# A change to a kernel

A Trainium2 kernel in raw Bass. Each change is traced through the code before it is run; then its result is given, and at the end why.

## The inputs

From the reference program:

~~~python
kernel_name = 'mk_gnn_preln_d4_gnn_r8_d6c7aa'
~~~

The reference program's inputs, by name, type and shape:

~~~text
x: float32 [1250, 512]
src: int32 [21250]
dst: int32 [21250]
edge_type_4: int32 [21250]
edge_type_8: int32 [21250]
edge_weight: float32 [21250]
L0_gnn_W: float32 [512, 512]
L0_gnn_a: float32 [1024, 1]
L0_gnn_base_w: float32 [512, 512]
L0_gnn_spline_w: float32 [512, 512, 8]
L1_gnn_W: float32 [1024, 512]
L1_gnn_b: float32 [512]
L2_gnn_basis0: float32 [4, 512, 512]
L2_gnn_comp0: float32 [8, 4]
L2_gnn_bias0: float32 [512]
L2_gnn_loop0: float32 [512, 512]
L2_gnn_basis1: float32 [4, 512, 512]
L2_gnn_comp1: float32 [8, 4]
L2_gnn_bias1: float32 [512]
L2_gnn_loop1: float32 [512, 512]
L3_gnn_W: float32 [4, 512, 512]
L3_gnn_att_src: float32 [4, 8, 64]
L3_gnn_att_dst: float32 [4, 8, 64]
L3_gnn_bias: float32 [4, 512]
L3_gnn_sem_W1: float32 [512, 256]
L3_gnn_sem_b1: float32 [256]
L3_gnn_sem_W2: float32 [256, 1]
~~~

## The kernel

This version passes the check below. Parts that the changes do not touch are left out, as marked.

~~~python
import math
from contextlib import ExitStack
import concourse.bass as bass
from concourse import mybir
F32 = mybir.dt.float32
I32 = mybir.dt.int32
U32 = mybir.dt.uint32
BF16 = mybir.dt.bfloat16
ALU = mybir.AluOpType
ACT = mybir.ActivationFunctionType
AX = mybir.AxisListType
P = 128
N = 1250
D = 512
KC = D // P
T = -(-N // P)
NP = T * P
LAST = N - (T - 1) * P
E = 21250
EP, EC = 125, 170
R4, R8, BASES = 4, 8, 4
H, C = 8, 64
SEM_D = 256
NBA, NBB = T * R4, T
G = 8
PSLOTS = 4
def chunks(buckets):
    return -(-((E + buckets * (P - 1)) // P) // G) * G
NCA, NCB = chunks(NBA), chunks(NBB)
AW = D + H
# ... lines 31 to 33 left out
F = 4
# ... lines 35 to 38 left out
def wait_at_least(eng, sem, value):
    if not (isinstance(value, int) and value <= 0):
        eng.wait_ge(sem, value)
def peeled(eng, n, body):
    body(0)
    if n > 2:
        with eng.Fori(1, n - 1) as i:
            body(i)
    body(n - 1)
class Core:
    pass
def semaphore(m, nc, name):
# ... lines 51 to 58 left out
        self.eng, self.sem, self.base, self.k = eng, sem, 0, 0
# ... lines 60 to 63 left out
    def rounds(self, n, per, body, loop=peeled):
# ... lines 65 to 71 left out
def alone(eng, m):
    eng.sem_inc(m.gate, 1)
def offsets(nc, engine, places, c, n, last):
    _, values = nc.values_load_multi_w_load_instructions(
        places[0:1, bass.ds(c, n)], engines=(engine,), min_val=0, max_val=last,
        skip_runtime_bounds_check_because="the places are worked out from bucket numbers, which are bounded")
    return values
class Scatter:
    def __init__(self, m, nc, name, table):
        sem = lambda n: semaphore(m, nc, f"{name}_{n}")
        self.m, self.table = m, table
# ... lines 83 to 106 left out
def prepare(m, nc):
    ks = ExitStack()
    with ks:
        sem = lambda n: semaphore(m, nc, n)
        used = [0]
        def sb(rows, shape, d=F32):
# ... lines 113 to 144 left out
        def positions(v, turn, o):
# ... lines 146 to 148 left out
            cube = lambda a: a[:, 0:nb * EC].rearrange("p (b c) -> p b c", b=nb)
# ... lines 150 to 192 left out
        with nc.Block() as block:
# ... lines 194 to 208 left out
            def _(pool):
# ... lines 210 to 217 left out
                pool.memset(m.ident[:, :], 0.0).then_inc(made, 1)
# ... lines 219 to 225 left out
            def _(pe):
                pe.wait_ge(made, 8)
                bucket_ends(pe, 0, 1)
            @block.vector
            def _(v):
# ... lines 231 to 243 left out
                src, dst, ty4, ty8 = (ints[:, f, :] for f in range(4))
# ... lines 245 to 264 left out
def normalise_setup(m, v, ch, stats, mv, rstd, nbias, root_asked, root_done):
    for t in range(T):
        last = v.bn_stats(stats[:, t * 6:t * 6 + 6], m.x[:, t * D:(t + 1) * D])
    ch.link(last)
    for t in range(T):
        last = v.bn_aggr(mv[:, 2 * t:2 * t + 2], stats[:, 6 * t:6 * t + 6])
    ch.link(last)
    both = mv[:, :].rearrange("p (t k) -> p t k", k=2)
    v.tensor_scalar(rstd[:, :], both[:, :, 1], EPS, None, ALU.add).then_inc(root_asked, 1)
    v.wait_ge(root_done, 1)
    ch.link(v.reciprocal(rstd[:, :], rstd[:, :]))
# ... lines 276 to 282 stand in the diff
        outs.append(("small", *small))
    Q = 2 * len(outs)
    BANKS = 6
    engine = ["v" if outs[q % len(outs)][0] != "table" or q % 2 else "a" for q in range(Q)] if outs else []
# ... lines 287 to 289 left out
    SLOTS = 4
# ... lines 291 to 295 left out
    with ks:
        sb = lambda n, s, d=F32: ks.enter_context(nc.sbuf_tensor(f"{name}_{n}", s, d))
        sem = lambda n: semaphore(m, nc, f"{name}_{n}")
        stats = sb("stats", [P, T * 6])
        mv = sb("mv", [P, T * 2])
        rstd = sb("rstd", [P, T])
        nbias = sb("nbias", [P, T])
        root_asked, root_done, norm_set = sem("root_asked"), sem("root_done"), sem("norm_set")
        h_ready, turned, h_turned, multiplied = sem("h_ready"), sem("turned"), sem("h_turned"), sem("multiplied")
# ... lines 305 to 310 stand in the diff
        def leave(eng, who, i, b):
            for o, out in enumerate(outs):
                q = b * len(outs) + o
                if engine[q] != who:
                    continue
                eng.wait_ge(multiplied, i * Q + q + 1)
                bank = m.ps[:, 2 + q % BANKS, :]
                kind = out[0]
                if kind == "table":
                    qt = b * n_tab + o
                    wait_at_least(eng, stored[qt % SLOTS], (i * (QT // SLOTS) + qt // SLOTS) * 16)
                    if not isinstance(i, int):
                        alone(eng, m)
                    dst = m.stage[:, qt % SLOTS, :]
                    ins = eng.tensor_copy(dst, bank) if who == "v" else eng.activation(dst, bank, ACT.Copy)
                else:
                    if not isinstance(i, int):
                        alone(eng, m)
                    w = out[1].shape[2]
                    ins = eng.tensor_copy(out[2][:, bass.ds(tile(i, b) * w, w)], bank[:, 0:w])
                ins.then_inc(left[who], 1)
        with nc.Block() as block:
            @block.vector
            def _(v):
                ch = Chain(v, dve)
                normalise_setup(m, v, ch, stats, mv, rstd, nbias, root_asked, root_done)
                v.sem_inc(norm_set, 1)
                def copy_hT(t, b):
                    v.wait_ge(turned, t + 1)
                    wait_at_least(v, multiplied, (t - 1) * len(outs))
                    v.tensor_copy(m.hT[:, b, 0:KC, :].rearrange("p k n -> p (k n)"), m.ps[:, b, :])\
                     .then_inc(h_turned, 1)
                def pair(i):
                    for b in range(2):
                        t = tile(i, b)
                        if not (isinstance(t, int) and t == T - 1):
                            copy_hT(t + 1, 1 - b)
                        leave(v, "v", i, b)
                if outs:
                    copy_hT(0, 0)
                    peeled(v, T // 2, pair)
# ... lines 352 to 354 left out
            def _(a):
# ... lines 356 to 358 left out
                def rows(t, i, b):
                    if outs:
                        wait_at_least(a, turned, t - 1)
                    if h_table is not None:
                        wait_at_least(a, h_stored[b], i * 16)
                    if not isinstance(i, int):
                        alone(a, m)
                    a.activation(m.h[:, b, :], m.x[:, bass.ds(t * D, D)], ACT.Relu,
                                 bias=nbias[:, bass.ds(t, 1)], scale=rstd[:, bass.ds(t, 1)]).then_inc(h_ready, 1)
                def pair(i):
                    for b in range(2):
                        t = tile(i, b)
# ... lines 371 to 376 stand in the diff
            def _(pe):
# ... lines 378 to 383 stand in the diff
                def pair(i):
                    for b in range(2):
                        t = tile(i, b)
                        if not (isinstance(t, int) and t == T - 1):
                            turn(t + 1, 1 - b)
                        pe.wait_ge(h_turned, t + 1)
                        for o, out in enumerate(outs):
                            q = b * len(outs) + o
                            back, z = before(q, Q, BANKS)
                            if not (isinstance(i, int) and i < back):
                                e = engine[z]
                                pe.wait_ge(left[e], (i - back) * per_round[e] + rank[z] + 1)
# ... lines 396 to 399 left out
                            last.then_inc(multiplied, 1)
# ... lines 401 to 406 left out
            def _(sp):
                def pair(i):
                    for b in range(2):
# ... lines 410 to 413 left out
                        for o in range(n_tab):
                            q, qt = b * len(outs) + o, b * n_tab + o
                            e = engine[q]
                            sp.wait_ge(left[e], i * per_round[e] + rank[q] + 1)
                            sp.dma_start(outs[o][2][bass.ds(t * P, P), :], m.stage[:, qt % SLOTS, :])\
                              .then_inc(stored[qt % SLOTS], 16)
# ... lines 420 to 431 left out
                def _(pool):
                    beside(pool)
def target_values(m, nc, name, n_chunks, buckets, records, places, table, out, beside=None):
# ... lines 435 to 437 left out
    with ks:
        sb = lambda n, s, d=F32: ks.enter_context(nc.sbuf_tensor(f"{name}_{n}", s, d))
        sem = lambda n: semaphore(m, nc, f"{name}_{n}")
        HS = 4
# ... lines 442 to 446 left out
        ident = sb("ident", [P, P], BF16)
        rest = m.h[:, :, :].rearrange("p s d -> p (s d)")[:, 0:buckets * W2].rearrange("p (b f) -> p b f", f=W2)
        hot, turned, copied, valued, taken = (sem(n) for n in ("hot", "turned", "copied", "valued", "taken"))
        split, summed, whole = sem("split"), sem("summed"), sem("whole")
        dve = sem("dve")
        rounds = n_chunks // (HS * F)
        flat = parts[:, :, :, :].rearrange("p b s f -> p (b s f)")
        with nc.Block() as block:
# ... lines 455 to 487 left out
                def _(pool):
                    beside(pool)
# ... lines 490 to 496 left out
                def body(i):
                    for w in range(HS):
                        q, u = HS * i + w, w % 2
                        if not (isinstance(q, int) and q + 1 >= HS * rounds):
                            turn(q + 1, 1 - u)
                        a.wait_ge(valued, q + 1)
                        wait_at_least(a, whole, q - 1)
                        a.activation(drawn[:, u, :], m.ps[:, 2 + u, 0:F * W3], ACT.Copy).then_inc(taken, 1)
                peeled(a, rounds, body)
            @block.tensor
            def _(pe):
# ... lines 508 to 517 left out
                def body(i):
                    for w in range(HS):
                        q, u = HS * i + w, w % 2
                        at = offsets(nc, mybir.EngineType.PE, places, q * F, F, (buckets - 1) * H)
                        if not (isinstance(q, int) and q + 1 >= HS * rounds):
                            turn(q + 1, (w + 1) % HS)
                        pe.wait_ge(copied, q + 1)
                        wait_at_least(pe, taken, q - 1)
                        for f in range(F):
                            last = pe.matmul(m.ps[:, 2 + u, f * W3:(f + 1) * W3], flipped[:, u, f * P:(f + 1) * P],
                                             flat[:, bass.ds(at[f] * 6, W3)], start=True, stop=True)
                        last.then_inc(valued, 1)
# ... lines 530 to 532 left out
        self.m, self.index, self.table, self.ring, self.width = m, index, table, ring, width
        self.indexed = semaphore(m, nc, f"{name}_indexed")
        self.fetched = [semaphore(m, nc, f"{name}_fetched{g}") for g in range(G)]
    def feed(self, a, c, g):
        a.copy(self.m.ib[:, g:g + 1], self.index[:, bass.ds(c, 1)]).then_inc(self.indexed, 1)
    def fetch(self, pool, c, g):
        pool.wait_ge(self.indexed, c + 1)
        alone(pool, self.m)
        pool.indirect_dma_start(out=self.ring[:, g, 0:self.width], out_offset=None, in_=self.table,
                                in_offset=bass.IndirectOffsetOnAxis(ap=self.m.ib[:, g:g + 1], axis=0))\
            .then_inc(self.fetched[g], 16)
def look_up(m, nc, name, n_chunks, records, table, raw, tile_hot, out):
    W3 = 3 * T
    HS = 4
# ... lines 547 to 549 left out
        sem = lambda n: semaphore(m, nc, f"{name}_{n}")
# ... lines 551 to 553 left out
        ident = sb("ident", [P, P], BF16)
        rest = sb("rest", [P, T])
        hot, turned, copied, valued, drawn, split, dve = (
            sem(n) for n in ("hot", "turned", "copied", "valued", "drawn", "split", "dve"))
        rounds = n_chunks // (HS * F)
# ... lines 559 to 575 left out
                def body(i):
                    for w in range(HS):
                        q = HS * i + w
                        if not (isinstance(q, int) and q + HS >= HS * rounds):
                            v.wait_ge(turned, q + 1)
                            heat(q + HS, w)
# ... lines 582 to 599 left out
                def body(i):
                    for w in range(HS):
                        q, u = HS * i + w, w % 2
                        if not (isinstance(q, int) and q + 1 >= HS * rounds):
                            turn(q + 1, 1 - u)
                        a.wait_ge(valued, q + 1)
                        alone(a, m)
                        a.activation(raw[:, bass.ds(q * (F * W3), F * W3)], m.ps[:, 2 + u, 0:F * W3], ACT.Copy)\
                         .then_inc(drawn, 1)
# ... lines 609 to 620 left out
                def body(i):
                    for w in range(HS):
                        q, u = HS * i + w, w % 2
                        if not (isinstance(q, int) and q + 1 >= HS * rounds):
                            turn(q + 1, (w + 1) % HS)
                        pe.wait_ge(copied, q + 1)
                        wait_at_least(pe, drawn, q - 1)
                        for f in range(F):
                            last = pe.matmul(m.ps[:, 2 + u, f * W3:(f + 1) * W3], flipped[:, u, f * P:(f + 1) * P],
                                             parts[:, :, :].rearrange("p s t -> p (s t)"), start=True, stop=True)
                        last.then_inc(valued, 1)
                peeled(pe, rounds, body)
def segment_max_one(m, nc, name, n_chunks, buckets, records, logits, places, best):
    HS = 4
    ks = ExitStack()
    with ks:
        sb = lambda n, s, d=F32: ks.enter_context(nc.sbuf_tensor(f"{name}_{n}", s, d))
        sem = lambda n: semaphore(m, nc, f"{name}_{n}")
        other = m.rows[:, 0:HS, :]
        marked = m.rows[:, HS:2 * HS, :]
        chunk_best = sb("chunk_best", [P, HS, F])
        parted, squared, filled, turned, reduced, taken, dve = (
            sem(n) for n in ("parted", "squared", "filled", "turned", "reduced", "taken", "dve"))
        rounds = n_chunks // (HS * F)
        with nc.Block() as block:
            @block.gpsimd
            def _(pool):
                def body(i):
                    for w in range(HS):
                        q = HS * i + w
                        wait_at_least(pool, filled, q + 1 - HS)
                        if not isinstance(i, int):
                            alone(pool, m)
                        pool.tensor_tensor(other[:, w, :].rearrange("p (f n) -> p f n", f=F),
                                           m.lanes[:, :].unsqueeze(1).broadcast_to([P, F, P]),
                                           records[:, bass.ds(q * F, F), B_LANE:B_LANE + 1].broadcast_to([P, F, P]),
                                           op=ALU.subtract).then_inc(parted, 1)
                peeled(pool, rounds, body)
# ... lines 659 to 664 left out
                def body(i):
                    for w in range(HS):
                        q = HS * i + w
                        if not (isinstance(q, int) and q + 1 >= HS * rounds):
                            square(q + 1, (w + 1) % HS)
                        a.wait_ge(squared, q + 1)
                        wait_at_least(a, turned, q + 1 - HS)
                        alone(a, m)
                        for f in range(F):
                            last = a.activation(marked[:, w, f * P:(f + 1) * P], other[:, w, f * P:(f + 1) * P],
                                                ACT.Identity, scale=-BIG, bias=logits[:, bass.ds((q * F + f) * H, 1)])
                        last.then_inc(filled, 1)
                peeled(a, rounds, body)
            @block.vector
            def _(v):
                def body(i):
                    for w in range(HS):
                        q = HS * i + w
                        v.wait_ge(turned, q + 1)
                        v.tensor_reduce(chunk_best[:, w, :], m.ps[:, w, :].rearrange("p (f e) -> p f e", f=F),
                                        AX.X, ALU.max).then_inc(reduced, 1)
                        at = offsets(nc, mybir.EngineType.DVE, places, q * F, F, (buckets - 1) * H)
                        v.wait_ge(reduced, q + 1)
                        wait_at_least(v, taken, q)
                        for f in range(F):
                            b = best[:, f, bass.ds(at[f], 1)]
                            last = v.tensor_tensor(b, b, chunk_best[:, w, f:f + 1], op=ALU.max)
                        last.then_inc(taken, 1)
                peeled(v, rounds, body)
                v.wait_ge(taken, HS * rounds)
                ch = Chain(v, dve)
                for f in range(1, F):
                    ch.link(v.tensor_tensor(best[:, 0, :], best[:, 0, :], best[:, f, :], op=ALU.max))
            @block.tensor
            def _(pe):
                def body(i):
                    for w in range(HS):
                        q = HS * i + w
                        pe.wait_ge(filled, q + 1)
                        wait_at_least(pe, reduced, q + 1 - HS)
                        for f in range(F):
                            last = pe.transpose(m.ps[:, w, f * P:(f + 1) * P], marked[:, w, f * P:(f + 1) * P],
# ... lines 707 to 715 stand in the diff
        sem = lambda n: semaphore(m, nc, f"{name}_{n}")
        masks = sb("masks", [P, PSLOTS, P])
        marked = m.rows[:, :, :].rearrange("p g d -> p (g d)").rearrange("p (s w) -> p s w", s=PSLOTS)
        ring = sb("ring", [P, G, H])
# ... lines 720 to 776 stand in the diff
                        heads_of(g % PSLOTS, H - n, H).rearrange("p (h n) -> p h n", h=n),
                        masks[:, g % PSLOTS, :].unsqueeze(1).broadcast_to([P, n, P]),
                        ring[:, g, H - n:H].unsqueeze(2).broadcast_to([P, n, P]), op=ALU.add).then_inc(filled_v, 1)
# ... lines 780 to 819 stand in the diff
    width = AW if sums else D
    ks = ExitStack()
    with ks:
        sb = lambda n, s, d=F32: ks.enter_context(nc.sbuf_tensor(f"{name}_{n}", s, d))
        sem = lambda n: semaphore(m, nc, f"{name}_{n}")
        onehot = sb("onehot", [P, PSLOTS, P])
        msg = m.stage
        indexed, hot, weighed, summed, added = (sem(n) for n in ("indexed", "hot", "weighed", "summed", "added"))
        fetched = [sem(f"fetched{g}") for g in range(G)]
        rounds = n_chunks // G
        weighed_a = sem("weighed_a")
        ON_ACT = 4
        prefetched = sem("prefetched")
        with nc.Block() as block:
            @block.sync
            def _(sp):
                for dst, src in prefetch:
                    sp.dma_start(dst, src).then_inc(prefetched, 16)
                if prefetch:
                    sp.wait_ge(prefetched, 16 * len(prefetch))
            @block.scalar
            def _(a):
                for g in range(G):
                    a.copy(m.ib[:, g:g + 1], index[:, g:g + 1]).then_inc(indexed, 1)
                if per_head:
                    def body(i):
                        for g in range(G):
                            c, s = i * G + g, g % PSLOTS
                            a.wait_ge(fetched[g], i * 16 + 16)
                            wait_at_least(a, summed, c + 1 - PSLOTS)
# ... lines 850 to 859 left out
                            a.copy(m.ib[:, (g - 1) % G:(g - 1) % G + 1], index[:, bass.ds(c - 1 + G, 1)]).then_inc(indexed, 1)
                    peeled(a, rounds, body)
                else:
                    with a.Fori(0, rounds - 1) as i:
                        for g in range(G):
                            a.wait_ge(summed, i * G + g + 1)
                            alone(a, m)
                            a.copy(m.ib[:, g:g + 1], index[:, bass.ds((i + 1) * G + g, 1)]).then_inc(indexed, 1)
            @block.gpsimd
            def _(pool):
                with pool.Fori(0, rounds) as i:
                    for g in range(G):
                        pool.wait_ge(indexed, i * G + g + 1)
                        alone(pool, m)
                        pool.indirect_dma_start(
                            out=m.rows[:, g, :], out_offset=None, in_=table,
                            in_offset=bass.IndirectOffsetOnAxis(ap=m.ib[:, g:g + 1], axis=0))\
                            .then_inc(fetched[g], 16)
            @block.vector
            def _(v):
                def heat(i, g):
                    c, s = i * G + g, g % PSLOTS
                    if weight is None:
                        v.tensor_scalar(onehot[:, s, :], m.lanes[:, :], lane(c), None, ALU.is_equal).then_inc(hot, 1)
# ... lines 884 to 895 left out
                def body(i):
                    for g in range(G):
                        c, s = i * G + g, g % PSLOTS
                        if g % F == 0:
                            at = offsets(nc, mybir.EngineType.DVE, places, c, F, (buckets - 1) * AW)
# ... lines 901 to 910 left out
            def _(pe):
                def body(i):
                    for g in range(G):
# ... lines 914 to 921 left out
                        rows = msg[:, s, :] if per_head else m.rows[:, g, :]
# ... lines 923 to 929 left out
        sem = lambda n: semaphore(m, nc, f"{name}_{n}")
# ... lines 931 to 933 left out
            def _(sp):
                for dst, src in loads:
                    sp.dma_start(dst, src).then_inc(loaded, 16)
            @block.vector
            def _(v):
                ch = Chain(v, dve)
                if loads:
                    v.wait_ge(loaded, 16 * len(loads))
                for w, row, groups, out in folds:
                    prod = m.scratch.rearrange("p (k d) -> p k d", k=KC)
                    ch.link(v.tensor_tensor(prod, w, row.unsqueeze(1).broadcast_to([P, KC, D]), op=ALU.mult))
                    for k in range(KC):
                        ch.link(v.tensor_reduce(out[:, k, :], prod[:, k, :].rearrange("p (g c) -> p g c", g=groups),
                                                AX.X, ALU.add))
def attention_table(m, nc, name, buckets, target, best, out_sb, own=None):
    ks = ExitStack()
    with ks:
        sem = lambda n: semaphore(m, nc, f"{name}_{n}")
# ... lines 952 to 973 left out
            def _(a):
                if own:
                    a.wait_ge(asked, 1)
                    a.activation(own[1], own[1], ACT.Exp).then_inc(done, 1)
# ... lines 978 to 980 left out
        sem = lambda n: semaphore(m, nc, f"{name}_{n}")
        dve, asked, done = sem("dve"), sem("asked"), sem("done")
        w = n_chunks * H
        cube = lambda a: a.rearrange("p (c h) -> p c h", h=H)
# ... lines 985 to 988 left out
            def _(v):
                ch = Chain(v, dve)
                link = ch.link
                link(v.tensor_tensor(cube(out[:, 0:w]), cube(logits[:, 0:w]), tg[:, :, 0:H], op=ALU.add))
                link(v.tensor_scalar(scr, out[:, 0:w], 0.2, None, ALU.mult))
                link(v.tensor_tensor(out[:, 0:w], out[:, 0:w], scr, op=ALU.max))
                link(v.tensor_tensor(cube(out[:, 0:w]), cube(out[:, 0:w]), tg[:, :, H:2 * H], op=ALU.subtract))
                v.tensor_scalar(out[:, 0:w], out[:, 0:w], 0.0, None, ALU.min).then_inc(asked, 1)
            @block.scalar
            def _(a):
                a.wait_ge(asked, 1)
                a.activation(out[:, 0:w], out[:, 0:w], ACT.Exp).then_inc(done, 1)
# ... lines 1001 to 1003 left out
        sem = lambda n: semaphore(m, nc, f"{name}_{n}")
        dve, stored, set_ = sem("dve"), sem("stored"), sem("set")
        with nc.Block() as block:
            @block.vector
            def _(v):
                ch = Chain(v, dve)
                for kind, dst, what in jobs:
                    if kind == "set":
                        ch.link(v.memset(dst, what))
                    elif kind == "copy":
                        ch.link(v.tensor_copy(dst, what))
                    elif kind == "add":
                        ch.link(v.tensor_tensor(dst, dst, what, op=ALU.add))
                v.sem_inc(set_, 1)
            @block.sync
            def _(sp):
                stores = [(d, w) for k, d, w in jobs if k == "store"]
                if stores:
                    sp.wait_ge(set_, 1)
                    for d, w in stores:
                        sp.dma_start(d, w).then_inc(stored, 16)
                    sp.wait_ge(stored, 16 * len(stores))
# ... lines 1026 to 1032 left out
        sem = lambda n: semaphore(m, nc, f"kan_{n}")
        weights = m.region[:, T * AW:T * AW + (R8 + 1) * KC * D].rearrange("p (j k d) -> p j k d", k=KC, d=D)
# ... lines 1035 to 1040 left out
        den_set, agg_ready, turned = (sem(n) for n in ("den_set", "agg_ready", "turned"))
# ... lines 1042 to 1048 left out
            def _(sp):
                scatter.load(sp, m.rc)
            @block.gpsimd
            def _(pool):
                scatter.run(pool, m.posC, m.rec_inA)
# ... lines 1054 to 1153 left out
        sem = lambda n: semaphore(m, nc, f"mean_{n}")
        bias = sb("bias", [P, D])
        rdeg = sb("rdeg", [P, T])
        loaded, deg_set, neigh_ready, turned, copied, whole, added = (
            sem(n) for n in ("loaded", "deg_set", "neigh_ready", "turned", "copied", "whole", "added"))
        h_in = [sem(f"h_in{b}") for b in range(2)]
# ... lines 1160 to 1163 left out
            def _(sp):
                sp.dma_start(bias[:, :], m.b1.rearrange("(a d) -> a d", a=1).broadcast_to([P, D])).then_inc(loaded, 16)
                def pair(i):
                    for b in range(2):
                        t = 2 * i + b
                        wait_at_least(sp, turned, t - 1)
                        sp.dma_start(m.rows[:, b, :], m.h_table[bass.ds(t * P, P), :]).then_inc(h_in[b], 16)
                peeled(sp, T // 2, pair)
            @block.scalar
            def _(a):
                a.wait_ge(deg_set, 1)
                def pair(i):
                    for b in range(2):
                        t = 2 * i + b
                        wait_at_least(a, turned, t - 1)
                        if not isinstance(i, int):
                            alone(a, m)
                        a.activation(m.h[:, b, :], m.region[:, bass.ds(t * AW, D)], ACT.Copy,
                                     scale=rdeg[:, bass.ds(t, 1)]).then_inc(neigh_ready, 1)
                peeled(a, T // 2, pair)
# ... lines 1184 to 1230 left out
def relational(m, nc, name, source, comp, bias, beside=None):
# ... lines 1232 to 1234 left out
        sem = lambda n: semaphore(m, nc, f"{name}_{n}")
# ... lines 1236 to 1240 left out
        weights = slab(0, BASES).rearrange("p (b k d) -> p b k d", b=BASES, k=KC)
# ... lines 1242 to 1245 left out
        few_in, h_ready, turned, h_turned = sem("few_in"), sem("h_ready"), sem("turned"), sem("h_turned")
        multiplied, own_ready = sem("multiplied"), sem("own_ready")
        hb_set, own_set, begun, mixed = sem("hb_set"), sem("own_set"), sem("begun"), sem("mixed")
        HALF = R8 // 2
        stored = [[sem(f"stored{b}{o}") for o in range(2)] for b in range(2)]
# ... lines 1251 to 1375 left out
                def _(pool):
                    beside(pool)
class Fold:
    def __init__(self, m, nc, name, weights, vectors, out):
        sem = lambda n: semaphore(m, nc, f"{name}_{n}")
        self.m, self.weights, self.vectors, self.out = m, weights, vectors, out
# ... lines 1382 to 1388 left out
        rows = [m.hT[:, o, KC:2 * KC, :].rearrange("p k n -> p (k n)") for o in range(2)]
# ... lines 1390 to 1420 left out
        sem = lambda n: semaphore(m, nc, f"fuse_{n}")
# ... lines 1422 to 1424 left out
        bias = m.stage
# ... lines 1426 to 1434 left out
        loaded, z_ready, turned, zT_set, pre_ready = (
            sem(n) for n in ("loaded", "z_ready", "turned", "zT_set", "pre_ready"))
        th_set, asked, answered, out_set, stored = (sem(n) for n in ("th_set", "asked", "answered", "out_set", "stored"))
# ... lines 1438 to 1583 left out
def gnn_kernel(nc, a):
    m = Core()
    m.x_in, m.src, m.dst, m.type4 = a["x_in"], a["src"], a["dst"], a["type4"]
# ... lines 1587 to 1592 left out
    with ks:
# ... lines 1594 to 1600 left out
        m.xt_table = dram("xt_table", (R4 * NP, D))
        m.source_table = dram("source_table", (R4 * NP, H))
        m.ps = ks.enter_context(nc.psum_tensor("ps", [P, 8, 512], F32))
# ... lines 1604 to 1606 left out
        m.rows = sb("rows", [P, G, D])
        m.ib = sb("ib", [P, G], U32)
        m.h = sb("h", [P, 2, D])
        m.stage = sb("stage", [P, 4, D])
        m.scratch = m.stage[:, :, :].rearrange("p s d -> p (s d)")
        m.hT = sb("hT", [P, 2, 2 * KC, P])
        m.ident = sb("ident", [P, P])
# ... lines 1614 to 1620 left out
        m.ix_src, m.ix_src8, m.ix_src4 = (sb(f"ix_{n}", [P, c], U32) for n, c in (("src", NCB), ("src8", NCB), ("src4", NCA)))
        m.ix_bdst = sb("ix_bdst", [P, NCB], U32)
        m.accA, m.maxA = (sb(n, [1, NCA], I32) for n in ("accA", "maxA"))
# ... lines 1624 to 1630 left out
        laneA = lambda c: m.ra[:, bass.ds(c, 1), A_LANE]
# ... lines 1632 to 1635 left out
        weights_at = lambda o, n=KC * D: m.region[:, T * AW + o * KC * D:T * AW + o * KC * D + n]
        cube = lambda ap: ap.rearrange("p (k d) -> p k d", d=D)
        by_k = lambda w: w.rearrange("(k p) d -> p k d", p=P)
        zero = ("set", m.region[:, 0:T * AW], 0.0)
        with ExitStack() as layer:
            sl = lambda n, s, d=F32: layer.enter_context(nc.sbuf_tensor(n, s, d))
            fold = sl("fold0", [P, KC, 2])
# ... lines 1643 to 1655 left out
            project(m, nc, "p0", h_table=m.h_table, small=(fold[:, :, :], st[:, :]),
                    beside=lambda pool: scatter.run(pool, m.posB, m.rec_inB),
                    then_vector=rest_of_positions, then_tensor=rest_of_ends,
                    then_sync=lambda sp: scatter.load(sp, m.rb))
            st3 = st[:, :].rearrange("p (t k) -> p t k", k=2)
            tgt = sl("tgt0", [P, T, H])
            best = sl("best0", [P, F, T * H])
            tt = sl("tt0", [P, T, 2 * H])
            logits, targets = edge[:, 0:NCB * H], edge[:, NCB * H:NCB * 3 * H]
# ... lines 1665 to 1667 left out
            weights = sl("ew0", [P, NCB * H])
# ... lines 1669 to 1693 left out
        fold = sb("fold3", [P, KC, R4 * 2 * H])
        with ExitStack() as layer:
            sl = lambda n, s, d=F32: layer.enter_context(nc.sbuf_tensor(n, s, d))
# ... lines 1697 to 1703 left out
            for n in range(2):
                relational(m, nc, f"r2{n}", ("norm", "mid")[n], m.comps[n], m.biases[n],
                           beside=folding.run if n else sort_a)
                aggregate(m, nc, f"a2{n}", NCB, T, m.ix_src8, laneC, m.rel_table, m.accC,
                          weight=lambda c: m.rc[:, bass.ds(c, 1), A_WEIGHT],
                          prefetch=relation_weights(1) if n == 0 else
                          [(cube(weights_at(r)), by_k(m.w3[r])) for r in range(R4)])
            fill(m, nc, "f22", [("add", m.x[:, :].rearrange("p (t d) -> p t d", d=D), acc_rows(m)[:, :, 0:D])])
        recycle_semaphores(m, nc)
        al = sb("al", [P, T * R4 * 2 * H])
        best = sb("best3", [P, NBA * H])
        m.self_w = sb("self_w", [P, NBA * H])
        tt = m.region[:, NBA * AW:NBA * (AW + 2 * H)].rearrange("p (b f) -> p b f", f=2 * H)
# ... lines 1717 to 1730 stand in the diff
            target_values(m, nc, "v3", NCA, NBA, m.ra, m.maxA, tt, targets,
                          beside=lambda pool: pool.memset(m.region[:, 0:NBA * AW], 0.0).then_inc(cleared, 1))
            weights = m.region[:, NBA * (AW + 2 * H):NBA * (AW + 2 * H) + NCA * H]
            edge_weights(m, nc, "e3", NCA, logits, targets, weights)
            col = lambda c, h=0, n=H: weights[:, bass.ds(c * H + h, n)]
            head = lambda c, h, n=1: col(c, h, n)
            aggregate(m, nc, "a3", NCA, NBA, m.ix_src4, laneA, m.xt_table, m.accA, head_weight=head, sums=col)
        fuse_relations(m, nc)
    return m
_NAMES = dict(x="x_in", src="src", dst="dst", edge_type_4="type4", edge_type_8="type8", edge_weight="weight",
# ... lines 1741 to 1755 left out
    for one, both in (("basis", "basis"), ("comp", "comps"), ("bias", "biases"), ("loop", "loops")):
# ... lines 1757 to 1766 left out
~~~

## The check

Each version is built for the chip and then run in the instruction-level simulator with its race detector on. The run must end, and the outputs must be finite and agree with the reference within bounds. A version can fail by a data race, a semaphore race, a deadlock, NaN or inf, wrong values, a read of memory that it has not written, or a refusal by the build. The simulator fills memory that was never written with NaN and refuses most reads of bytes that still belong to an earlier tile.

## Change 1, to the kernel above

~~~diff
--- before.py
+++ after.py
@@ -276,7 +276,7 @@
     ch.link(v.scalar_tensor_tensor(out=nbias[:, :], in0=both[:, :, 0], scalar=-1.0, in1=rstd[:, :],
                                    op0=ALU.mult, op1=ALU.mult))
 def project(m, nc, name, h_table=None, tables=(), small=None, beside=None, then_vector=None, then_tensor=None,
-            then_sync=None):
+            then_sync=None, keep=None):
     n_tab = len(tables)
     outs = [("table", w, d) for w, d in tables]
     if small:
@@ -305,6 +305,7 @@
         left = {"v": sem("left_v"), "a": sem("left_a")}
         stored = [sem(f"stored{s}") for s in range(SLOTS)]
         h_stored = [sem(f"h_stored{s}") for s in range(2)]
+        h_kept = sem("h_kept")
         dve = sem("dve")
         def tile(i, b):
             return i * 2 + b
@@ -371,6 +372,10 @@
                         if not (isinstance(t, int) and t == T - 1):
                             rows(t + 1, i + b, 1 - b)
                         leave(a, "a", i, b)
+                        if keep is not None:
+                            a.wait_ge(turned, t + 1)
+                            alone(a, m)
+                            a.activation(keep[:, bass.ds(t * D, D)], m.ps[:, b, :], ACT.Copy).then_inc(h_kept, 1)
                 rows(0, 0, 0)
                 peeled(a, T // 2, pair)
             @block.tensor
@@ -378,6 +383,8 @@
                 def turn(t, b):
                     pe.wait_ge(h_ready, t + 1)
                     wait_at_least(pe, h_turned, t - 1)
+                    if keep is not None:
+                        wait_at_least(pe, h_kept, t - 1)
                     for k in range(KC):
                         last = pe.transpose(m.ps[:, b, k * P:(k + 1) * P], m.h[:, b, k * P:(k + 1) * P], m.ident[:, :])
                     last.then_inc(turned, 1)
@@ -707,9 +714,12 @@
                                                 m.ident[:, :])
                         last.then_inc(turned, 1)
                 peeled(pe, rounds, body)
-def segment_max(m, nc, name, n_chunks, buckets, lane, index, table, logits, places, best):
+def segment_max(m, nc, name, n_chunks, buckets, lane, index, table, logits, places, best, h_turned, weights, products):
     ON_ACT, ON_POOL = 5, 2
     AHEAD, LAG = 4, 3
+    UNIT = R4 * KC
+    bank_of = [idx % 3 for idx in range(UNIT - 1)] + [1]
+    back = [next(d for d in range(1, UNIT) if bank_of[idx - d] == bank_of[idx]) for idx in range(UNIT)]
     ks = ExitStack()
     with ks:
         sb = lambda n, s, d=F32: ks.enter_context(nc.sbuf_tensor(f"{name}_{n}", s, d))
@@ -720,57 +730,97 @@
         chunk_best = sb("chunk_best", [P, 2, H])
         masked, kept, turned, reduced, taken = (sem(n) for n in ("masked", "kept", "turned", "reduced", "taken"))
         filled_a, filled_p, filled_v = (sem(f"filled_{n}") for n in "apv")
+        h_in, multiplied = sem("h_in"), sem("multiplied")
+        left = {"a": sem("left_a"), "v": sem("left_v")}
+        stored = [sem(f"stored{r}") for r in range(R4)]
         rows = Gather(m, nc, name, index, table, ring, H)
-        rounds = n_chunks // G
+        units = n_chunks // UNIT
+        assert units > T and UNIT % G == 0
         heads_of = lambda s, lo, hi: marked[:, s, lo * P:hi * P]
+        banks = lambda idx: m.ps[:, 2 * bank_of[idx]:2 * bank_of[idx] + 2, :]
+        hT = m.hT[:, 0, 0:KC, :]
+        def all_units(eng, body):
+            def unit(i):
+                for idx in range(UNIT):
+                    body(i, idx)
+            unit(0)
+            with eng.Fori(1, T) as i:
+                unit(i)
+            for i in range(T, units):
+                unit(i)
+        def leave(eng, who, i, r):
+            eng.wait_ge(multiplied, i * R4 + r + 1)
+            wait_at_least(eng, stored[r], i * 16)
+            dst, src = m.stage[:, r, :], m.ps[:, 6 + r % 2, :]
+            (eng.activation(dst, src, ACT.Copy) if who == "a" else eng.tensor_copy(dst, src)).then_inc(left[who], 1)
         with nc.Block() as block:
+            @block.sync
+            def _(sp):
+                def tile(i):
+                    for r in range(R4):
+                        sp.wait_ge(left["av"[r % 2]], i * 2 + r // 2 + 1)
+                        sp.dma_start(products[bass.ds(i * P + r * NP, P), :], m.stage[:, r, :]).then_inc(stored[r], 16)
+                peeled(sp, T, tile)
+                for q in stored:
+                    sp.wait_ge(q, 16 * T)
             @block.gpsimd
             def _(pool):
                 for c in range(AHEAD):
                     rows.fetch(pool, c, c % G)
-                def body(i):
-                    for g in range(G):
-                        c, s = i * G + g, g % PSLOTS
-                        if not (isinstance(c, int) and c + AHEAD >= n_chunks):
-                            rows.fetch(pool, c + AHEAD, (g + AHEAD) % G)
-                        pool.wait_ge(rows.fetched[g], 16 * i + 16)
-                        wait_at_least(pool, turned, c + 1 - PSLOTS)
-                        pool.wait_ge(masked, c + 1)
-                        pool.tensor_tensor(
-                            heads_of(s, ON_ACT, ON_ACT + ON_POOL).rearrange("p (h n) -> p h n", h=ON_POOL),
-                            masks[:, s, :].unsqueeze(1).broadcast_to([P, ON_POOL, P]),
-                            ring[:, g, ON_ACT:ON_ACT + ON_POOL].unsqueeze(2).broadcast_to([P, ON_POOL, P]),
-                            op=ALU.add).then_inc(filled_p, 1)
-                peeled(pool, rounds, body)
+                def body(i, idx):
+                    c, g, s = i * UNIT + idx, idx % G, idx % PSLOTS
+                    if not (isinstance(c, int) and c + AHEAD >= n_chunks):
+                        rows.fetch(pool, c + AHEAD, (g + AHEAD) % G)
+                    pool.wait_ge(rows.fetched[g], 16 * ((UNIT // G) * i + idx // G) + 16)
+                    wait_at_least(pool, turned, c + 1 - PSLOTS)
+                    pool.wait_ge(masked, c + 1)
+                    pool.tensor_tensor(
+                        heads_of(s, ON_ACT, ON_ACT + ON_POOL).rearrange("p (h n) -> p h n", h=ON_POOL),
+                        masks[:, s, :].unsqueeze(1).broadcast_to([P, ON_POOL, P]),
+                        ring[:, g, ON_ACT:ON_ACT + ON_POOL].unsqueeze(2).broadcast_to([P, ON_POOL, P]),
+                        op=ALU.add).then_inc(filled_p, 1)
+                all_units(pool, body)
             @block.scalar
             def _(a):
+                def turn_in(i):
+                    wait_at_least(a, multiplied, i * R4)
+                    if not isinstance(i, int):
+                        alone(a, m)
+                    a.activation(hT.rearrange("p k n -> p (k n)"), h_turned[:, bass.ds(i * D, D)], ACT.Copy).then_inc(h_in, 1)
                 for g in range(G):
                     rows.feed(a, g, g)
-                def body(i):
-                    for g in range(G):
-                        c, s = i * G + g, g % PSLOTS
-                        a.wait_ge(rows.fetched[g], 16 * i + 16)
-                        wait_at_least(a, turned, c + 1 - PSLOTS)
-                        a.wait_ge(masked, c + 1)
-                        for h in range(ON_ACT):
-                            last = a.activation(heads_of(s, h, h + 1), masks[:, s, :], ACT.Identity,
-                                                bias=ring[:, g, h:h + 1])
-                        last.then_inc(filled_a, 1)
-                        a.copy(logits[:, bass.ds(c * H, H)], ring[:, g, :]).then_inc(kept, 1)
-                        if isinstance(c, int) and (c < LAG or c - LAG + G >= n_chunks):
-                            continue
+                turn_in(0)
+                def body(i, idx):
+                    c, g, s = i * UNIT + idx, idx % G, idx % PSLOTS
+                    a.wait_ge(rows.fetched[g], 16 * ((UNIT // G) * i + idx // G) + 16)
+                    wait_at_least(a, turned, c + 1 - PSLOTS)
+                    a.wait_ge(masked, c + 1)
+                    for h in range(ON_ACT):
+                        last = a.activation(heads_of(s, h, h + 1), masks[:, s, :], ACT.Identity,
+                                            bias=ring[:, g, h:h + 1])
+                    last.then_inc(filled_a, 1)
+                    if g % 2:
+                        a.copy(logits[:, bass.ds((c - 1) * H, 2 * H)],
+                               ring[:, g - 1:g + 1, :].rearrange("p g h -> p (g h)")).then_inc(kept, 1)
+                    if not (isinstance(c, int) and (c < LAG or c - LAG + G >= n_chunks)):
                         a.wait_ge(turned, c - LAG + 1)
-                        a.wait_ge(kept, c - LAG + 1)
+                        a.wait_ge(kept, i * (UNIT // 2) + (idx - LAG) // 2 + 1)
                         alone(a, m)
                         rows.feed(a, c - LAG + G, (g - LAG) % G)
-                peeled(a, rounds, body)
+                    if not (isinstance(i, int) and i >= T):
+                        if idx == 3 and not (isinstance(i, int) and i == 0):
+                            turn_in(i)
+                        if idx in (6, 14):
+                            leave(a, "a", i, idx // 6 // 2 * 2)
+                all_units(a, body)
             @block.vector
             def _(v):
                 def mask(c, s):
                     v.tensor_scalar(masks[:, s, :], m.lanes[:, :], lane(c), -BIG, ALU.not_equal, ALU.mult)\
                      .then_inc(masked, 1)
-                def fill_rest(i, c, g):
-                    v.wait_ge(rows.fetched[g], 16 * i + 16)
+                def fill_rest(i, idx):
+                    c, g = i * UNIT + idx, idx % G
+                    v.wait_ge(rows.fetched[g], 16 * ((UNIT // G) * i + idx // G) + 16)
                     v.wait_ge(masked, c + 1)
                     n = H - ON_ACT - ON_POOL
                     v.tensor_tensor(
@@ -780,40 +830,52 @@
                 for s in range(PSLOTS):
                     mask(s, s)
                 for g in range(2):
-                    fill_rest(0, g, g)
-                def body(i):
-                    for g in range(G):
-                        c, s = i * G + g, g % PSLOTS
-                        v.wait_ge(turned, c + 1)
-                        v.tensor_reduce(chunk_best[:, g % 2, :],
-                                        m.ps[:, 2 * s:2 * s + 2, :].rearrange("p a b -> p (a b)")
-                                        .rearrange("p (h e) -> p h e", e=P), AX.X, ALU.max).then_inc(reduced, 1)
-                        if g % F == 0:
-                            at = offsets(nc, mybir.EngineType.DVE, places, c, F, (buckets - 1) * H)
-                        if not (isinstance(c, int) and c + PSLOTS >= n_chunks):
-                            mask(c + PSLOTS, s)
-                        if not (isinstance(c, int) and c + 2 >= n_chunks):
-                            wait_at_least(v, turned, c + 3 - PSLOTS)
-                            fill_rest(i + (g + 2) // G, c + 2, (g + 2) % G)
-                        v.wait_ge(reduced, c + 1)
-                        wait_at_least(v, taken, c)
-                        b = best[:, bass.ds(at[g % F], H)]
-                        v.tensor_tensor(b, b, chunk_best[:, g % 2, :], op=ALU.max).then_inc(taken, 1)
-                peeled(v, rounds, body)
+                    fill_rest(0, g)
+                at = []
+                def body(i, idx):
+                    c, g, s = i * UNIT + idx, idx % G, idx % PSLOTS
+                    v.wait_ge(turned, c + 1)
+                    v.tensor_reduce(chunk_best[:, g % 2, :], banks(idx).rearrange("p a b -> p (a b)")
+                                    .rearrange("p (h e) -> p h e", e=P), AX.X, ALU.max).then_inc(reduced, 1)
+                    if g % F == 0:
+                        at[:] = offsets(nc, mybir.EngineType.DVE, places, c, F, (buckets - 1) * H)
+                    if not (isinstance(c, int) and c + PSLOTS >= n_chunks):
+                        mask(c + PSLOTS, s)
+                    if not (isinstance(c, int) and c + 2 >= n_chunks):
+                        wait_at_least(v, turned, c + 3 - PSLOTS)
+                        fill_rest(i, idx + 2)
+                    v.wait_ge(reduced, c + 1)
+                    wait_at_least(v, taken, c)
+                    b = best[:, bass.ds(at[g % F], H)]
+                    v.tensor_tensor(b, b, chunk_best[:, g % 2, :], op=ALU.max).then_inc(taken, 1)
+                    if idx == 8 and not (isinstance(i, int) and i >= T):
+                        leave(v, "v", i, 1)
+                    if idx == 0 and not (isinstance(i, int) and (i == 0 or i > T)):
+                        leave(v, "v", i - 1, 3)
+                all_units(v, body)
             @block.tensor
             def _(pe):
-                def body(i):
-                    for g in range(G):
-                        c, s = i * G + g, g % PSLOTS
-                        pe.wait_ge(filled_a, c + 1)
-                        pe.wait_ge(filled_p, c + 1)
-                        pe.wait_ge(filled_v, c + 1)
-                        wait_at_least(pe, reduced, c + 1 - PSLOTS)
-                        for h in range(H):
-                            last = pe.transpose(m.ps[:, 2 * s + h // 4, (h % 4) * P:(h % 4 + 1) * P],
-                                                heads_of(s, h, h + 1), m.ident[:, :])
-                        last.then_inc(turned, 1)
-                peeled(pe, rounds, body)
+                def body(i, idx):
+                    c, s = i * UNIT + idx, idx % PSLOTS
+                    pe.wait_ge(filled_a, c + 1)
+                    pe.wait_ge(filled_p, c + 1)
+                    pe.wait_ge(filled_v, c + 1)
+                    wait_at_least(pe, reduced, c + 1 - back[idx])
+                    for h in range(H):
+                        last = pe.transpose(m.ps[:, 2 * bank_of[idx] + h // 4, (h % 4) * P:(h % 4 + 1) * P],
+                                            heads_of(s, h, h + 1), m.ident[:, :])
+                    last.then_inc(turned, 1)
+                    if isinstance(i, int) and i >= T:
+                        return
+                    r, k = idx // KC, idx % KC
+                    if idx == 0:
+                        pe.wait_ge(h_in, i + 1)
+                    if k == 0:
+                        wait_at_least(pe, left["av"[r % 2]], i * 2 + r // 2)
+                    p = pe.matmul(m.ps[:, 6 + r % 2, :], hT[:, k, :], weights[r][:, k, :], start=k == 0, stop=k == KC - 1)
+                    if k == KC - 1:
+                        p.then_inc(multiplied, 1)
+                all_units(pe, body)
 def aggregate(m, nc, name, n_chunks, buckets, index, lane, table, places, weight=None, head_weight=None, sums=None,
               prefetch=()):
     per_head = head_weight is not None
@@ -1717,14 +1779,15 @@
         al3 = al[:, :].rearrange("p (b f) -> p b f", f=2 * H)
         with ExitStack() as layer:
             sl = lambda n, s, d=F32: layer.enter_context(nc.sbuf_tensor(n, s, d))
-            project(m, nc, "p3", tables=[(cube(weights_at(r)), m.xt_table[r * NP:(r + 1) * NP, :]) for r in range(R4)],
-                    small=(fold[:, :, :], al[:, :]))
+            h_turned = weights_at(R4, T * D)
+            project(m, nc, "p3", small=(fold[:, :, :], al[:, :]), keep=h_turned)
             al4 = al[:, :].rearrange("p (t r f) -> p t r f", r=R4, f=2 * H)
             fill(m, nc, "f3", [("copy", m.ix_src4[:, :], m.ra[:, :, A_SRC4]), ("copy", best[:, :].rearrange("p (b h) -> p b h", h=H), al3[:, :, 0:H])] +
                  [("store", m.source_table[r * NP:(r + 1) * NP, :].rearrange("(t p) h -> p t h", p=P), al4[:, :, r, 0:H])
                   for r in range(R4)])
             logits, targets = edge[:, 0:NCA * H], edge[:, NCA * H:NCA * 3 * H]
-            segment_max(m, nc, "m3", NCA, NBA, laneA, m.ix_src4, m.source_table, logits, m.maxA, best)
+            segment_max(m, nc, "m3", NCA, NBA, laneA, m.ix_src4, m.source_table, logits, m.maxA, best,
+                        h_turned, [cube(weights_at(r)) for r in range(R4)], m.xt_table)
             attention_table(m, nc, "t3", NBA, al3[:, :, H:2 * H], best[:, :].rearrange("p (b h) -> p b h", h=H), tt,
                             own=(al3[:, :, 0:H], m.self_w[:, :].rearrange("p (b h) -> p b h", h=H)))
             cleared = semaphore(m, nc, "cleared3")
~~~

### Trace

1. The diff, in order.
- `project` gains `keep=None` and the semaphore `h_kept`. After `leave`, ScalarE copies `m.ps[:, b, :]` into `keep`, and `turn` waits on `h_kept`.
- `segment_max` gains `h_turned, weights, products`, `UNIT`, `bank_of`, `back`, and semaphores `h_in`, `multiplied`, `left`, `stored`. Units of 16 chunks replace rounds of 8.
- A sync block stores `m.stage` slots to `products`.
- Pool is re-indexed.
- ScalarE gains `turn_in`, paired logits copies and `leave` at idx 6 and 14.
- VectorE reads `banks(idx)` and leaves at idx 8 and 0.
- PE places transposes in banks 0-5 and matmuls in banks 6-7.
- The call sites drop the tables of p3 and put `h_turned` at `weights_at(R4, T*D)`.

2. Sizes. T=10. NBA=40, so (21250+5080)/128 rounds down to 205, then up to NCA=208. `units`=208/16=13 > 10, and 16%8=0, so the assertion holds and no chunk is dropped. `all_units` runs 0, then 1..9 in the loop, then 10, 11, 12.

3. Does `h_turned` overlap live data? It spans floats 5200+4·2048=13392 to 18512. The kan view proves the region reaches 23632. The four w3 slabs end at 13392. `tt` starts at 20800. The buffer behind `logits` and `targets` has its definition left out, but `target_values` fills `targets` while Pool clears 0:20800 beside it, so that buffer is not in this range. The clear comes in a later block than the new matmuls.

4. Project with `keep`, first trips. ScalarE: `rows(0)`, `rows(1)`, then waits turned≥1 and copies bank 0. PE: turn(0), turn(1), and turn(2) needs h_kept≥1, which is tile 0's copy. The wait ahead of that copy needs only turn(0). For tile 9, turned≥10 comes from turn(9), issued in the trip for tile 8. There is no cycle. Bank b is rewritten for t+2 only when h_kept≥t+1 (`wait_at_least(pe, h_kept, t - 1)` with t replaced by t+2) and h_turned≥t+1. The WAR is covered for both readers.

5. Two readers of one bank. VectorE's `copy_hT` and the new ScalarE copy both begin on turned≥t+1 and both read `m.ps[:, b, :]`. Nothing orders them. The Trainium skill's PSUM page says that a ScalarE read and a VectorE read of the same bank and quadrant at once collide on silicon, with an error and wrong data. As memory contents go, two reads do not conflict. Whether the simulator's detector counts read against read is not shown by the printed lines. This stays open as the one real exposure.

6. p3 now has outs=[small], Q=2, both entries on "v". p0 runs the same out list. The new combination is no table with `h_table` None, which may leave the sync loop empty. The deciding lines 406-431 are partly left out.

7. PSUM rotation. `bank_of` is 0,1,2 repeated up to idx 14 (2), then idx 15 is 1. `back`: idx 0 looks at 15 (1), 14 (2), 13 (1), 12 (0), giving 4. Idx 1 finds 15, giving 2. Idx 2 finds 14, giving 4. Idx 15 finds 13, giving 2; the others give 3. For c=16, reduced≥13 means that chunk 12 is reduced, the last one in banks 0-1. For c=17, reduced≥16 covers chunk 15. Every reuse is guarded, and neighbouring chunks never share a pair.

8. Product banks. r=0,2 use bank 6, which ScalarE leaves; r=1,3 use bank 7, which VectorE leaves. r=2 waits left a≥2i+1 and next unit's r=0 waits ≥2i+2. r=3 and the next r=1 do the same for v. `idx // 6 // 2 * 2` gives 0 at 6 and 2 at 14. While r=1 fills bank 7, ScalarE drains 6. No engine pair meets in a bank here. Each group spans four `body` calls with transposes between them, but those start in banks 0-5, so their flags do not clear bits of bank 6 or 7.

9. Could PE hang on `h_in`? Unit i, idx 0: PE transposes chunk 16i and increments turned before waiting h_in≥i+1. ScalarE supplies it at its idx 3. To arrive it needs masks up to 16i+3 (VectorE's trip for 16i-1 makes that one), turned≥16i, and for the feed turned≥16i+1, already given. `turn_in` waits multiplied≥4i, the end of the previous unit. Those arrive without PE's idx 1.

10. The other waits. ScalarE idx 6 waits multiplied≥4i+1 from PE idx 3; PE idx 8 waits for that leave. VectorE idx 8 waits 4i+2 from PE idx 7; PE idx 12 waits for it. VectorE idx 0 of the next unit waits 4i+4 from PE idx 15; PE idx 4 waits for it. Filled chunk 15 was made by VectorE at idx 13. All dependencies point backwards.

11. Ends. VectorE leaves (9,3) in integer unit 10, since `i > T` is false there; unit 11 leaves none. ScalarE runs `turn_in` for 0..9 and leaves twice in each. So left a=20 and left v=20; sync's last tile asks 2·9+2=20. Sync finally waits stored≥160 on every slot.

12. Stage slots. `leave` for i waits stored[r]≥16i, so the previous store has landed in full. One DMA is outstanding per semaphore, hence no partial count can meet the wait. Tile i goes to rows i·128+r·1280, the same layout as before.

13. Gather ring. Chunk 16i+idx is in fetch round 2i+idx//8, matching the waits; `fill_rest` at idx 16 gives 2i+2 with slot 0, correct. Pair copies read g-1 and g, both already waited on. For kept at idx 0, (-3)//2+1=-1 gives 8i-1. Chunk 16i-3 is odd and its pair is number 8i-1. At c=3 the wait is 1, made at c=1. Slots are not refilled before both halves are copied.

14. Marked and mask slots. VectorE fills c+2 after turned≥c-1, i.e. chunk c-2 is turned. Mask c+4 is written after turned≥c+1. `at[:]` is refreshed at each multiple of 4 and used within the next four chunks, also across the loop entry.

15. Values and operands. `keep` holds [feature, k·128+row]. `turn_in` restores it to hT, and the product is `hT[:, k, :]` against `weights[r][:, k, :]`, start at k=0, stop at 3, 512 fp32 in one bank. Both operands are in SBUF. hT is overwritten only after the previous unit's last matmul. fp32 ScalarE copies of PSUM are legal.

16. Weighing. The hand-offs in `segment_max` all close. The riskiest new access is the overwrite of `m.hT` by `turn_in`, closed by `wait_at_least(a, multiplied, i * R4)` and `pe.wait_ge(h_in, i + 1)`. What remains is the unordered pair of PSUM reads in `project`, a bank conflict if reads count, and the unseen sync tail of p3. A pass is expected, with B as the main alternative.

Verdict before the run: it passes the check (chance of passing: 70 in 100).

### Result

The version failed with a data race.

~~~text
PsumBankConflict: PSUM bank conflict (core 0): Activation READ(ps) and the earlier DVE READ(ps) both use PSUM bank 0, partitions 0-31, and nothing orders them: the earlier instruction is DVE instruction #2928 and engine Activation is only synchronized with DVE instructions through #2927.
Prior Instruction I-10679 : DVE TensorCopy wait:S[p3_turned]>=1 out=[dt.float32@hT_set:[[2048, 128], [1, 512]]] in=[dt.float32@ps_set:[[4096, 128], [1, 512]]]  update:S[p3_h_turned]++1
Current Instruction I-10744 : ACT Activation out=[dt.float32@region_set+13392:[[23632, 128], [1, 512]]] in=[dt.float32@ps_set:[[4096, 128], [1, 512]], 0, 1, 0] func=ActivationFunctionType.Copy  update:S[p3_h_kept]++1
~~~

## Trying a fix

Step 5 found this pair: DVE #2928 is `copy_hT` (waiting `p3_turned` >= 1), and the Activation read into `region_set+13392` is the new `keep` copy. Both read bank 0. ScalarE must wait for VectorE's copy, which `h_turned` already counts.

~~~diff
--- before.py
+++ after.py
@@ -374,5 +374,5 @@
                         leave(a, "a", i, b)
                         if keep is not None:
-                            a.wait_ge(turned, t + 1)
+                            a.wait_ge(h_turned, t + 1)
                             alone(a, m)
                             a.activation(keep[:, bass.ds(t * D, D)], m.ps[:, b, :], ACT.Copy).then_inc(h_kept, 1)
~~~

`copy_hT` for tile t waits `turned` >= t + 1, so its `h_turned` count orders ScalarE after both the transpose and VectorE's read. No cycle appears: that copy needs matmuls only through tile t - 2 and a transpose that needs `h_kept` >= t - 1, both earlier. The recounted banks of `segment_max` show no second pair. The left-out tail of p3 and the later blocks, hidden so far by this stop, keep some risk. Chance of passing: 85 in 100.

The patched version passed the check.

The run confirms that one wait closes the reported conflict and that the check meets nothing later, `segment_max` included; the patched version was not run on a chip. It cures the fault: `h_turned` at t + 1 also implies `turned` at t + 1, so the replaced wait loses no order. It gives up the overlap of the two reads of one bank, which was the fault itself. PE's `h_kept` wait stays: PE's next write must still come after ScalarE's copy, because ScalarE still reads the bank.

## Why change 1 failed

The rule that decides is on the Trainium skill's PSUM page: two engines may not access one bank and quadrant at once, reads against reads included. The race detector holds to the same rule.

Before the change, each transposed bank had one reader, VectorE's `copy_hT`, and `wait_at_least(pe, h_turned, t - 1)` kept PE's next write behind it. ScalarE's `leave` adds no order either, since no output of p3 is on "a".

A chip would be harmed whenever the reads overlap: the page measured ScalarE-read with VectorE-read raising `PSUM_COLLISION`, with wrong data mostly returned.

The trace in hindsight. Step 5 went wrong in its weighing, not in its facts. It named both readers, said "Nothing orders them", and cited the page's collision rule. It then kept the matter open because "Whether the simulator's detector counts read against read is not shown by the printed lines". Step 16 turned that doubt into a forecast of a pass.

The check as stated runs the kernel with a race detector on, and the page counts reads against reads as a collision. Two equal waits, `v.wait_ge(turned, t + 1)` and `a.wait_ge(turned, t + 1)`, were enough to make a failure the forecast.

Step 4's "The WAR is covered for both readers" is true, but it only orders PE's next write after the reads; it says nothing between the readers. Step 6 noted that both entries are on "v" without drawing the consequence for ScalarE's `leave`. The recounts in steps 2, 3, 7, 11 and 13 hold, and the patched version passed with those parts untouched.

To carry over. When a change gives a PSUM bank a second reader on another engine, look for an order between the two reads, by a wait of one reader on the other or through a third engine. A shared wait on the producer alone leaves a ScalarE read and a VectorE read of one bank and quadrant unordered, so they can run at once, which the PSUM page counts as a collision.
